# A change to a kernel

A Trainium2 kernel in Tile for eight cores. Each change is traced through the code before it is run; then its result is given, and at the end why.

## The inputs

From the reference program:

~~~python
kernel_name = 'mk_perceiver_d1_seqx_r4_5c6122'
~~~

The reference program's inputs, by name, type and shape, before any split over the cores:

~~~text
x: bfloat16 [8, 64, 256]
ctx_1024: bfloat16 [8, 1601, 256]
L0_xattn_Wq: bfloat16 [256, 256]
L0_xattn_bq: bfloat16 [256]
L0_xattn_Wk: bfloat16 [256, 256]
L0_xattn_bk: bfloat16 [256]
L0_xattn_Wv: bfloat16 [256, 256]
L0_xattn_bv: bfloat16 [256]
L0_xattn_Wo: bfloat16 [256, 256]
L0_xattn_bo: bfloat16 [256]
L0_attn_key: bfloat16 [4, 512, 256]
L0_attn_value: bfloat16 [4, 512, 256]
L0_attn_in_proj_weight: bfloat16 [768, 256]
L0_attn_out_proj_weight: bfloat16 [256, 256]
L0_ffn_Wg: bfloat16 [256, 8]
L0_ffn_bg: bfloat16 [8]
L0_ffn_W1: bfloat16 [8, 256, 1024]
L0_ffn_b1: bfloat16 [8, 1024]
L0_ffn_W2: bfloat16 [8, 1024, 256]
L0_ffn_b2: bfloat16 [8, 256]
~~~

## The kernel

This version passes the check below.

~~~python
from concourse import mybir
import concourse.bass as bass
BF = mybir.dt.bfloat16
F32 = mybir.dt.float32
ACT = mybir.ActivationFunctionType
ALU = mybir.AluOpType
AX = mybir.AxisListType
NK = 1601
NCH = 13
def input_shard_spec():
    b = (("core_a", "core_b", "hbm"), None, None)
    return {"x": b, "ctx_1024": b}
def kernel(tc, ins, outs):
    nc = tc.nc
    out = outs[0]
    with (
        tc.sbuf_pool(name="const", bufs=1) as cp,
        tc.sbuf_pool(name="big", bufs=1) as bp,
        tc.sbuf_pool(name="work", bufs=3) as wp,
        tc.psum_pool(name="ps_s", bufs=4) as ps_s,
        tc.psum_pool(name="ps_a", bufs=1) as ps_a,
        tc.psum_pool(name="ps_m", bufs=3) as ps_m,
    ):
        body(tc, nc, ins, out, cp, bp, wp, ps_s, ps_a, ps_m)
def body(tc, nc, ins, out, cp, bp, wp, ps_s, ps_a, ps_m):
    V, S, P, T, D = nc.vector, nc.scalar, nc.gpsimd, nc.tensor, nc.sync
    x_sb = bp.tile([64, 256], BF, name="x_sb")
    D.dma_start(out=x_sb[:], in_=ins["x"][0])
    def load_w(name, ap, eng):
        t = bp.tile([128, 2, 256], BF, name=name)
        eng.dma_start(out=t[:], in_=ap.rearrange("(c p) i -> p c i", p=128))
        return t
    wk = load_w("wk", ins["L0_xattn_Wk"], S)
    ctx = bp.tile([128, NCH, 256], BF, name="ctx")
    cin = ins["ctx_1024"][0]
    cmain = cin[0:1536].rearrange("(p c) d -> p c d", c=12)
    D.dma_start(out=ctx[:, 0:4], in_=cmain[:, 0:4])
    wq = load_w("wq", ins["L0_xattn_Wq"], S)
    wv = load_w("wv", ins["L0_xattn_Wv"], S)
    D.dma_start(out=ctx[:, 4:8], in_=cmain[:, 4:8])
    D.dma_start(out=ctx[:, 8:12], in_=cmain[:, 8:12])
    D.dma_start(out=ctx[0:65, 12], in_=cin[1536:1601])
    def col(name, ap):
        t = cp.tile([128, 2], BF, name=name)
        with nc.allow_non_contiguous_dma(reason="256 bias values"):
            P.dma_start(out=t[:], in_=ap.rearrange("(c p) -> p c", p=128))
        return t
    bq = col("bq", ins["L0_xattn_bq"])
    bk = col("bk", ins["L0_xattn_bk"])
    bv = col("bv", ins["L0_xattn_bv"])
    bo = cp.tile([1, 256], BF, name="bo")
    P.dma_start(out=bo[:], in_=ins["L0_xattn_bo"].rearrange("(o d) -> o d", o=1))
    wo = load_w("wo", ins["L0_xattn_Wo"], D)
    wi = bp.tile([128, 6, 256], BF, name="wi")
    D.dma_start(out=wi[:], in_=ins["L0_attn_in_proj_weight"].rearrange("(c p) i -> p c i", p=128))
    wo2 = load_w("wo2", ins["L0_attn_out_proj_weight"], D)
    wg = cp.tile([128, 2, 8], BF, name="wg")
    D.dma_start(out=wg[:], in_=ins["L0_ffn_Wg"].rearrange("(c p) e -> p c e", p=128))
    bg = cp.tile([1, 8], BF, name="bg")
    D.dma_start(out=bg[:], in_=ins["L0_ffn_bg"].rearrange("(o d) -> o d", o=1))
    b1 = cp.tile([8, 8, 128], BF, name="b1")
    D.dma_start(out=b1[:], in_=ins["L0_ffn_b1"].rearrange("e (j p) -> j e p", p=128))
    b2 = cp.tile([8, 256], BF, name="b2")
    D.dma_start(out=b2[:], in_=ins["L0_ffn_b2"][:, :])
    w1, w2 = [], []
    for e in range(8):
        a = bp.tile([128, 2, 1024], BF, name=f"w1_{e}")
        D.dma_start(out=a[:], in_=ins["L0_ffn_W1"][e].rearrange("(k p) h -> p k h", p=128))
        w1.append(a)
        a = bp.tile([128, 8, 256], BF, name=f"w2_{e}")
        D.dma_start(out=a[:], in_=ins["L0_ffn_W2"][e].rearrange("(j p) d -> p j d", p=128))
        w2.append(a)
    ident = cp.tile([128, 128], BF, name="ident")
    P.memset(ident[:], 0.0)
    P.affine_select(out=ident[:], in_=ident[:], compare_op=ALU.not_equal, fill=1.0, base=0,
                    pattern=[[-1, 128]], channel_multiplier=1)
    eps = cp.tile([128, 1], F32, name="eps")
    P.memset(eps[:], 1e-5)
    ones = cp.tile([128, 128], BF, name="ones")
    P.memset(ones[:], 1.0)
    S.preload_act_table_set("natural_log_exp_and_others")
    bmask = cp.tile([128, 8, 64], BF, name="bmask")
    P.memset(bmask[:], 1.0)
    P.affine_select(out=bmask[:], in_=bmask[:], compare_op=ALU.is_ge, fill=0.0, base=0,
                    pattern=[[-16, 8], [0, 64]], channel_multiplier=1)
    P.affine_select(out=bmask[:], in_=bmask[:], compare_op=ALU.is_ge, fill=0.0, base=15,
                    pattern=[[16, 8], [0, 64]], channel_multiplier=-1)
    vaug = bp.tile([128, NCH, 16, 17], BF, name="vaug")
    P.memset(vaug[:, :, :, 16:17], 1.0)
    cmask = cp.tile([64, 8, 64], BF, name="cmask")
    P.memset(cmask[:], 0.0)
    P.affine_select(out=cmask[:], in_=cmask[:], compare_op=ALU.is_ge, fill=-1e30, base=0,
                    pattern=[[0, 8], [-1, 64]], channel_multiplier=1)
    blk8 = cp.tile([8, 8, 64], BF, name="blk8")
    P.memset(blk8[:], 0.0)
    P.affine_select(out=blk8[:], in_=blk8[:], compare_op=ALU.not_equal, fill=1.0, base=0,
                    pattern=[[-1, 8], [0, 64]], channel_multiplier=1)
    v2 = bp.tile([128, 16, 17], BF, name="v2")
    P.memset(v2[:], 0.0)
    v2v = v2[:].rearrange("p (g a) d -> p g a d", a=2)
    P.memset(v2v[0:64, :, 0, 16:17], 1.0)
    P.memset(v2v[64:128, :, 1, 16:17], 1.0)
    def bank(dtype=F32, cols=512):
        return ps_m.tile([128, cols], dtype, tag="m", name="mbank")
    def transpose_w(src, oc0, name, cols=None):
        dst = bp.tile([128, 2, 256], BF, name=name)
        ps = bank(BF, 512)
        pv = ps[:].rearrange("p (k o) -> p k o", k=2)
        for k in range(2):
            for oc in range(2):
                T.transpose(pv[:, k, oc * 128:(oc + 1) * 128], src[:, oc0 + oc, k * 128:(k + 1) * 128], ident[:])
        V.tensor_copy(dst[:], pv)
        return dst
    def layernorm(xin, name, dup=1):
        st = wp.tile([64, 6], F32, tag="st", name="st")
        V.bn_stats(st[:], xin)
        mv = wp.tile([64, 2], F32, tag="mv", name="mv")
        V.bn_aggr(mv[:], st[:])
        lv = wp.tile([64, 1], F32, tag="lv", name="lv")
        S.activation(lv[:], mv[:, 1:2], ACT.Ln, bias=eps[0:64])
        rs = wp.tile([64, 1], F32, tag="rs", name="rs")
        S.activation(rs[:], lv[:], ACT.Exp, scale=-0.5)
        xn = wp.tile([64, 256], BF, tag="xn", name="xn")
        V.tensor_scalar(xn[:], xin, mv[:, 0:1], rs[:], op0=ALU.subtract, op1=ALU.mult)
        ps = bank(BF, 128)
        pv = ps[:].rearrange("p (k t) -> p k t", k=2)
        for k in range(2):
            T.transpose(pv[:, k], xn[:, k * 128:(k + 1) * 128], ident[0:64, 0:64])
        xT = bp.tile([128, 2, dup * 64], BF, name=name)
        for i in range(dup):
            V.tensor_copy(xT[:, :, i * 64:(i + 1) * 64], pv)
        return xT
    wkT = transpose_w(wk, 0, "wkT")
    xn1T = layernorm(x_sb[:], "xn1T")
    wqT = transpose_w(wq, 0, "wqT")
    psq = bank(F32, 128)
    pqv = psq[:].rearrange("p (c t) -> p c t", c=2)
    for c in range(2):
        for k in range(2):
            T.matmul(pqv[:, c], wqT[:, k, c * 128:(c + 1) * 128], xn1T[:, k], start=(k == 0), stop=(k == 1))
    qT = bp.tile([128, 2, 64], BF, name="qT")
    qblk = []
    for c in range(2):
        V.tensor_scalar(qT[:, c], pqv[:, c], bq[:, c:c + 1], 0.25, op0=ALU.add, op1=ALU.mult)
        qb = bp.tile([128, 8, 64], BF, name=f"qblk{c}")
        V.tensor_tensor(qb[:], qT[:, c].unsqueeze(1).to_broadcast([128, 8, 64]), bmask[:], op=ALU.mult)
        qblk.append(qb)
    wvT = transpose_w(wv, 0, "wvT")
    ctxT = bp.tile([128, 2, 13 * 128], BF, name="ctxT")
    KT = bp.tile([128, 2, 13 * 128], BF, name="KT")
    bkf = cp.tile([128, 2], F32, name="bkf")
    V.tensor_copy(bkf[:], bk[:])
    acc = ps_a.tile([128, 8, 34], F32, name="acc")
    first = [True]
    def group(chs):
        n = len(chs) * 128 if chs[0] < 12 else 65
        kp = 128 if chs[0] < 12 else 65
        c0 = chs[0] * 128
        ps = bank(BF, 1024)
        pv = ps[:].rearrange("p (k n) -> p k n", k=2)
        for i, ch in enumerate(chs):
            for k in range(2):
                T.transpose(pv[:, k, i * 128:i * 128 + kp], ctx[0:kp, ch, k * 128:(k + 1) * 128], ident[0:kp, 0:kp])
        V.tensor_copy(ctxT[:, :, c0:c0 + n], pv[:, :, 0:n])
        for c in range(2):
            ps = bank()
            for k in range(2):
                T.matmul(ps[:, 0:n], wkT[:, k, c * 128:(c + 1) * 128], ctxT[:, k, c0:c0 + n], start=(k == 0), stop=(k == 1))
            V.tensor_scalar(KT[:, c, c0:c0 + n], ps[:, 0:n], bkf[:, c:c + 1], None, op0=ALU.add)
        for i in range(0, len(chs), 2):
            sub = chs[i:i + 2]
            ps = bank()
            pv = ps[:].rearrange("p (j h d) -> p j h d", j=2, d=16)
            for j, ch in enumerate(sub):
                for k in range(2):
                    T.matmul(ps[0:kp, j * 256:(j + 1) * 256], ctxT[:, k, ch * 128:ch * 128 + kp], wvT[:, k], start=(k == 0), stop=(k == 1))
            V.tensor_copy(vaug[0:kp, sub[0]:sub[0] + len(sub), :, 0:16], pv[0:kp, 0:len(sub)])
    def scores(ch, c):
        kp = 128 if ch < 12 else 65
        ps = ps_s.tile([128, 512], F32, tag="s", name="s")
        T.matmul(ps[0:kp], KT[:, c, ch * 128:ch * 128 + kp], qblk[c][:], start=True, stop=True)
        pt = wp.tile([128, 512], BF, tag="pt", bufs=4, name="pt")
        S.activation(pt[0:kp], ps[0:kp], ACT.Exp)
        for pp in range(4):
            g = c * 4 + pp
            T.matmul(acc[:, g], pt[0:kp, pp * 128:(pp + 1) * 128],
                     vaug[0:kp, ch, 2 * g:2 * g + 2].rearrange("p h d -> p (h d)"),
                     start=first[0], stop=(ch == 12), skip_group_check=True)
            first[0] = False
    for chs in ([0, 1, 2, 3], [4, 5, 6, 7], [8, 9, 10, 11], [12]):
        group(chs)
        for ch in chs:
            for c in range(2):
                scores(ch, c)
    woP = []
    ps = bank(BF, 512)
    pv = ps[:].rearrange("p (a o) -> p a o", a=2)
    woq = bp.tile([128, 2, 2, 8, 16], BF, name="woq")
    P.tensor_copy(woq[:], wo[:].rearrange("p c (g a d) -> p c a g d", a=2, d=16))
    for a in range(2):
        for oc in range(2):
            T.transpose(pv[:, a, oc * 128:(oc + 1) * 128], woq[:, oc, a].rearrange("p g d -> p (g d)"), ident[:])
    woP = bp.tile([128, 2, 256], BF, name="woP")
    V.tensor_copy(woP[:], pv)
    bvb = cp.tile([128, 2, 64], BF, name="bvb")
    bvp = cp.tile([128, 2], BF, name="bvp")
    with nc.allow_non_contiguous_dma(reason="256 bias values"):
        for g in range(8):
            P.dma_start(out=bvp[16 * g:16 * g + 16], in_=ins["L0_xattn_bv"][32 * g:32 * g + 32].rearrange("(a d) -> d a", a=2))
    V.tensor_copy(bvb[:], bvp[:].unsqueeze(2).to_broadcast([128, 2, 64]))
    ps = bank(F32, 256)
    T.matmul(ps[0:64], ones[0:1, 0:64], bo[:], start=True, stop=False)
    for a in range(2):
        T.matmul(ps[0:64], bvb[:, a], woP[:, a], start=False, stop=(a == 1))
    xb = bp.tile([64, 256], F32, name="xb")
    V.tensor_tensor(xb[:], ps[0:64], x_sb[:], op=ALU.add)
    wiqT = transpose_w(wi, 0, "wiqT")
    wikT = transpose_w(wi, 2, "wikT")
    wivT = transpose_w(wi, 4, "wivT")
    wo2T = transpose_w(wo2, 0, "wo2T")
    O = bp.tile([128, 8, 16], BF, name="O")
    rec = wp.tile([128, 8], F32, tag="rec", name="rec")
    for a in range(2):
        r = slice(64 * a, 64 * a + 64)
        V.reciprocal(rec[r], acc[r, :, 17 * a + 16])
        V.tensor_tensor(O[r], acc[r, :, 17 * a:17 * a + 16], rec[r].unsqueeze(2).to_broadcast([64, 8, 16]), op=ALU.mult)
    ps = bank(BF, 128)
    T.transpose(ps[:], O[:].rearrange("p g d -> p (g d)"), ident[:])
    OT = bp.tile([128, 2, 64], BF, name="OT")
    V.tensor_copy(OT[:], ps[:].rearrange("p (a q) -> p a q", a=2))
    ps = bank(F32, 256)
    for a in range(2):
        T.matmul(ps[0:64], OT[:, a], woP[:, a], start=(a == 0), stop=(a == 1))
    x1 = bp.tile([64, 256], F32, name="x1")
    V.tensor_tensor(x1[:], ps[0:64], xb[:], op=ALU.add)
    s2 = ps_s.tile([128, 512], F32, tag="s", name="s2")
    for c in range(2):
        T.matmul(s2[64 * c:64 * c + 64], ident[0:64, 0:64], cmask[:].rearrange("p h k -> p (h k)"), start=True, stop=False)
    xn2T = layernorm(x1[:], "xn2T", 2)
    ps = bank(F32, 256)
    pqk = ps[:].rearrange("p (s c t) -> p s c t", s=2, c=2)
    for s, w in ((1, wikT), (0, wiqT)):
        for c in range(2):
            for k in range(2):
                T.matmul(pqk[:, s, c], w[:, k, c * 128:(c + 1) * 128], xn2T[:, k, 0:64], start=(k == 0), stop=(k == 1))
    psv = bank(F32, 256)
    for k in range(2):
        T.matmul(psv[:], xn2T[:, k], wivT[:, k], start=(k == 0), stop=(k == 1))
    kT2 = wp.tile([128, 2, 64], BF, name="kT2")
    V.tensor_copy(kT2[:], pqk[:, 1])
    qT2 = wp.tile([128, 2, 64], BF, name="qT2")
    S.activation(qT2[:], pqk[:, 0], ACT.Copy, scale=0.25)
    for c in range(2):
        kb = wp.tile([128, 8, 64], BF, tag="kb", name="kb")
        V.tensor_tensor(kb[:], kT2[:, c].unsqueeze(1).to_broadcast([128, 8, 64]), bmask[:], op=ALU.mult)
        T.matmul(s2[64 * c:64 * c + 64], qT2[:, c], kb[:].rearrange("p h k -> p (h k)"), start=False, stop=True)
    pvv = psv[:].rearrange("p (g a d) -> p g a d", a=2, d=16)
    S.activation(v2v[0:64, :, 0, 0:16], pvv[0:64, :, 0], ACT.Copy)
    S.activation(v2v[64:128, :, 1, 0:16], pvv[64:128, :, 1], ACT.Copy)
    s2v = s2[:].rearrange("p (h k) -> p h k", h=8)
    nm = wp.tile([128, 8], F32, name="nm")
    V.tensor_reduce(nm[:], s2v, axis=AX.X, op=ALU.max, negate=True)
    sh = wp.tile([128, 8, 64], F32, name="sh")
    V.tensor_tensor(sh[:], s2v, nm[:].unsqueeze(2).to_broadcast([128, 8, 64]), op=ALU.add)
    p2 = wp.tile([128, 512], BF, name="p2")
    S.activation(p2[:], sh[:].rearrange("p h k -> p (h k)"), ACT.Exp)
    ps = bank(BF, 512)
    pv = ps[:].rearrange("p (g t) -> p g t", g=4)
    for hp in range(4):
        T.transpose(pv[:, hp], p2[:, hp * 128:(hp + 1) * 128], ident[:])
    pT2 = wp.tile([128, 4, 128], BF, name="pT2")
    V.tensor_copy(pT2[:], pv)
    o2 = bank(F32, 272)
    for c in range(2):
        for hp in range(4):
            g = c * 4 + hp
            T.matmul(o2[0:64, g * 34:(g + 1) * 34], pT2[:, hp, c * 64:(c + 1) * 64],
                     v2[:, 2 * g:2 * g + 2].rearrange("p h d -> p (h d)"), start=True, stop=True)
    o2v = o2[0:64].rearrange("p (h d) -> p h d", d=17)
    rec2 = wp.tile([64, 16], F32, name="rec2")
    V.reciprocal(rec2[:], o2v[:, :, 16])
    on2 = wp.tile([64, 16, 16], BF, name="on2")
    V.tensor_tensor(on2[:], o2v[:, :, 0:16], rec2[:].unsqueeze(2).to_broadcast([64, 16, 16]), op=ALU.mult)
    on2f = on2[:].rearrange("p h d -> p (h d)")
    ps = bank(BF, 128)
    pv = ps[:].rearrange("p (k t) -> p k t", k=2)
    for k in range(2):
        T.transpose(pv[:, k], on2f[:, k * 128:(k + 1) * 128], ident[0:64, 0:64])
    oT2 = wp.tile([128, 2, 64], BF, name="oT2")
    V.tensor_copy(oT2[:], pv)
    ps = bank(F32, 256)
    for k in range(2):
        T.matmul(ps[0:64], oT2[:, k], wo2T[:, k], start=(k == 0), stop=(k == 1))
    x2 = bp.tile([64, 256], F32, name="x2")
    V.tensor_tensor(x2[:], ps[0:64], x1[:], op=ALU.add)
    xn3T = layernorm(x2[:], "xn3T")
    hbanks = {}
    def up(e):
        ps = ps_s.tile([128, 512], F32, tag="s", name="h")
        T.matmul(ps[:], b1[:, e], blk8[:].rearrange("p j t -> p (j t)"), start=True, stop=False, skip_group_check=True)
        for j in range(8):
            for k in range(2):
                T.matmul(ps[:, j * 64:(j + 1) * 64], w1[e][:, k, j * 128:(j + 1) * 128], xn3T[:, k],
                         start=False, stop=(k == 1), skip_group_check=True)
        hbanks[e] = ps
    psl = bank(F32, 8)
    T.matmul(psl[0:64], ones[0:1, 0:64], bg[:], start=True, stop=False)
    for k in range(2):
        T.matmul(psl[0:64], xn3T[:, k], wg[:, k], start=False, stop=(k == 1))
    lg = wp.tile([64, 8], F32, name="lg")
    V.tensor_copy(lg[:], psl[0:64])
    m8 = wp.tile([64, 8], F32, name="m8")
    V.max(m8[:], lg[:])
    nm1 = wp.tile([64, 1], F32, name="nm1")
    V.tensor_scalar(nm1[:], m8[:, 0:1], -0.5, None, op0=ALU.mult)
    th = wp.tile([64, 8], F32, name="th")
    S.activation(th[:], lg[:], ACT.Tanh, bias=nm1[:], scale=0.5)
    dn = wp.tile([64, 8], F32, name="dn")
    V.tensor_scalar(dn[:], th[:], -1.0, 1.0, op0=ALU.mult, op1=ALU.add)
    V.reciprocal(dn[:], dn[:])
    ex = wp.tile([64, 8], F32, name="ex")
    sm = wp.tile([64, 1], F32, name="sm")
    V.scalar_tensor_tensor(ex[:], th[:], 1.0, dn[:], op0=ALU.add, op1=ALU.mult, accum_out=sm[:])
    V.reciprocal(sm[:], sm[:])
    sel = wp.tile([64, 8], F32, name="sel")
    V.tensor_scalar(sel[:], lg[:], m8[:, 1:2], sm[:], op0=ALU.is_ge, op1=ALU.mult)
    gt = wp.tile([64, 8], BF, name="gt")
    V.tensor_tensor(gt[:], ex[:], sel[:], op=ALU.mult)
    dg = wp.tile([64, 8, 64], BF, name="dg")
    V.tensor_tensor(dg[:], gt[:].unsqueeze(2).to_broadcast([64, 8, 64]),
                    ident[0:64, 0:64].unsqueeze(1).to_broadcast([64, 8, 64]), op=ALU.mult)
    psg = bank(F32, 512)
    T.matmul(psg[:], ones[0:64, :], dg[:].rearrange("p e t -> p (e t)"), start=True, stop=True)
    gb = wp.tile([128, 8, 64], BF, name="gb")
    V.tensor_copy(gb[:], psg[:].rearrange("p (e t) -> p e t", e=8))
    psgt = bank(BF, 64)
    T.transpose(psgt[0:8], gt[:], ident[0:64, 0:64])
    gT = wp.tile([8, 64], BF, name="gT")
    V.tensor_copy(gT[:], psgt[0:8])
    yps = ps_a.tile([128, 2, 64], F32, tag="acc", name="yps")
    for c in range(2):
        T.matmul(yps[:, c], b2[:, c * 128:(c + 1) * 128], gT[:], start=(c == 0), stop=False, skip_group_check=True)
    def down(e):
        h = wp.tile([128, 8, 64], BF, tag="h", name="h")
        S.activation(h[:].rearrange("p j t -> p (j t)"), hbanks[e][:], ACT.Gelu)
        hg = wp.tile([128, 8, 64], BF, tag="hg", name="hg")
        V.tensor_tensor(hg[:], h[:], gb[:, e].unsqueeze(1).to_broadcast([128, 8, 64]), op=ALU.mult)
        for c in range(2):
            for j in range(8):
                T.matmul(yps[:, c], w2[e][:, j, c * 128:(c + 1) * 128], hg[:, j],
                         start=False, stop=(e == 7 and j == 7), skip_group_check=True)
    up(0)
    up(1)
    for e in range(8):
        if e + 2 < 8:
            up(e + 2)
        down(e)
    yT = wp.tile([128, 2, 64], BF, name="yT")
    V.tensor_copy(yT[:], yps[:])
    ps = bank(BF, 256)
    for c in range(2):
        T.transpose(ps[0:64, c * 128:(c + 1) * 128], yT[:, c], ident[:])
    mine = bp.tile([64, 256], BF, name="mine")
    V.tensor_tensor(mine[:], ps[0:64], x2[:], op=ALU.add)
    every = bp.tile([64, 8, 256], BF, name="every")
    with tc.collective(replica_groups=[list(range(8))], shared_outs=[every[:]], sems=1) as cc:
        (recv,) = cc.sems
        cc.remote_dma_broadcast_einops(every[:], mine[:], remote_sem=recv, repeat="R p f -> S p R f")
        cc.wait_inc(recv, 16, acquire=[every[:]])
    D.dma_start(out=out.rearrange("r p f -> p r f"), in_=every[:])
~~~

## The check

Each version is built for the chip and then run in the instruction-level simulator with its race detector on. The run must end, and the outputs must be finite and agree with the reference within bounds. A version can fail by a data race, a semaphore race, a deadlock, NaN or inf, wrong values, a read of memory that it has not written, or a refusal by the build. The simulator fills memory that was never written with NaN and refuses most reads of bytes that still belong to an earlier tile. Tile gives a tile its slot at its first write; tiles of one tag take their slots in the order in which the code first writes them, while other ready work may be reordered; a deadlock over slots is found when the kernel is built.

## Change 1, to the kernel above

~~~diff
--- before.py
+++ after.py
@@ -5,8 +5,8 @@
 ACT = mybir.ActivationFunctionType
 ALU = mybir.AluOpType
 AX = mybir.AxisListType
-NK = 1601
 NCH = 13
+GROUPS = ([0, 1], [2, 3, 4, 5], [6, 7, 8, 9], [10, 11, 12])
 def input_shard_spec():
     b = (("core_a", "core_b", "hbm"), None, None)
     return {"x": b, "ctx_1024": b}
@@ -22,38 +22,43 @@
         tc.psum_pool(name="ps_m", bufs=3) as ps_m,
     ):
         body(tc, nc, ins, out, cp, bp, wp, ps_s, ps_a, ps_m)
+def kp_of(ch):
+    return 128 if ch < 12 else 65
 def body(tc, nc, ins, out, cp, bp, wp, ps_s, ps_a, ps_m):
     V, S, P, T, D = nc.vector, nc.scalar, nc.gpsimd, nc.tensor, nc.sync
-    x_sb = bp.tile([64, 256], BF, name="x_sb")
-    D.dma_start(out=x_sb[:], in_=ins["x"][0])
     def load_w(name, ap, eng):
         t = bp.tile([128, 2, 256], BF, name=name)
         eng.dma_start(out=t[:], in_=ap.rearrange("(c p) i -> p c i", p=128))
         return t
+    def row(name, ap, n):
+        t = cp.tile([n, 256], BF, name=name)
+        return t
+    x_sb = bp.tile([64, 256], BF, name="x_sb")
+    D.dma_start(out=x_sb[:], in_=ins["x"][0])
     wk = load_w("wk", ins["L0_xattn_Wk"], S)
     ctx = bp.tile([128, NCH, 256], BF, name="ctx")
     cin = ins["ctx_1024"][0]
     cmain = cin[0:1536].rearrange("(p c) d -> p c d", c=12)
-    D.dma_start(out=ctx[:, 0:4], in_=cmain[:, 0:4])
+    D.dma_start(out=ctx[:, 0:2], in_=cmain[:, 0:2])
     wq = load_w("wq", ins["L0_xattn_Wq"], S)
-    wv = load_w("wv", ins["L0_xattn_Wv"], S)
-    D.dma_start(out=ctx[:, 4:8], in_=cmain[:, 4:8])
-    D.dma_start(out=ctx[:, 8:12], in_=cmain[:, 8:12])
+    bq = cp.tile([1, 256], BF, name="bq")
+    S.dma_start(out=bq[:], in_=ins["L0_xattn_bq"].rearrange("(o d) -> o d", o=1))
+    wv = load_w("wv", ins["L0_xattn_Wv"], D)
+    bk = cp.tile([128, 2], BF, name="bk")
+    with nc.allow_non_contiguous_dma(reason="256 bias values"):
+        S.dma_start(out=bk[:], in_=ins["L0_xattn_bk"].rearrange("(c p) -> p c", p=128))
+    D.dma_start(out=ctx[:, 2:6], in_=cmain[:, 2:6])
+    bv = cp.tile([128, 256], BF, name="bv")
+    S.dma_start(out=bv[:], in_=ins["L0_xattn_bv"].rearrange("(o d) -> o d", o=1).to_broadcast([128, 256]))
+    D.dma_start(out=ctx[:, 6:10], in_=cmain[:, 6:10])
+    D.dma_start(out=ctx[:, 10:12], in_=cmain[:, 10:12])
     D.dma_start(out=ctx[0:65, 12], in_=cin[1536:1601])
-    def col(name, ap):
-        t = cp.tile([128, 2], BF, name=name)
-        with nc.allow_non_contiguous_dma(reason="256 bias values"):
-            P.dma_start(out=t[:], in_=ap.rearrange("(c p) -> p c", p=128))
-        return t
-    bq = col("bq", ins["L0_xattn_bq"])
-    bk = col("bk", ins["L0_xattn_bk"])
-    bv = col("bv", ins["L0_xattn_bv"])
-    bo = cp.tile([1, 256], BF, name="bo")
-    P.dma_start(out=bo[:], in_=ins["L0_xattn_bo"].rearrange("(o d) -> o d", o=1))
     wo = load_w("wo", ins["L0_xattn_Wo"], D)
     wi = bp.tile([128, 6, 256], BF, name="wi")
     D.dma_start(out=wi[:], in_=ins["L0_attn_in_proj_weight"].rearrange("(c p) i -> p c i", p=128))
     wo2 = load_w("wo2", ins["L0_attn_out_proj_weight"], D)
+    bo = cp.tile([64, 256], BF, name="bo")
+    D.dma_start(out=bo[:], in_=ins["L0_xattn_bo"].rearrange("(o d) -> o d", o=1).to_broadcast([64, 256]))
     wg = cp.tile([128, 2, 8], BF, name="wg")
     D.dma_start(out=wg[:], in_=ins["L0_ffn_Wg"].rearrange("(c p) e -> p c e", p=128))
     bg = cp.tile([1, 8], BF, name="bg")
@@ -70,46 +75,58 @@
         a = bp.tile([128, 8, 256], BF, name=f"w2_{e}")
         D.dma_start(out=a[:], in_=ins["L0_ffn_W2"][e].rearrange("(j p) d -> p j d", p=128))
         w2.append(a)
+    S.preload_act_table_set("natural_log_exp_and_others")
     ident = cp.tile([128, 128], BF, name="ident")
-    P.memset(ident[:], 0.0)
+    V.memset(ident[:], 0.0)
     P.affine_select(out=ident[:], in_=ident[:], compare_op=ALU.not_equal, fill=1.0, base=0,
                     pattern=[[-1, 128]], channel_multiplier=1)
     eps = cp.tile([128, 1], F32, name="eps")
-    P.memset(eps[:], 1e-5)
+    V.memset(eps[:], 1e-5)
     ones = cp.tile([128, 128], BF, name="ones")
-    P.memset(ones[:], 1.0)
-    S.preload_act_table_set("natural_log_exp_and_others")
+    V.memset(ones[:], 1.0)
     bmask = cp.tile([128, 8, 64], BF, name="bmask")
-    P.memset(bmask[:], 1.0)
+    V.memset(bmask[:], 0.25)
     P.affine_select(out=bmask[:], in_=bmask[:], compare_op=ALU.is_ge, fill=0.0, base=0,
                     pattern=[[-16, 8], [0, 64]], channel_multiplier=1)
     P.affine_select(out=bmask[:], in_=bmask[:], compare_op=ALU.is_ge, fill=0.0, base=15,
                     pattern=[[16, 8], [0, 64]], channel_multiplier=-1)
     vaug = bp.tile([128, NCH, 16, 17], BF, name="vaug")
-    P.memset(vaug[:, :, :, 16:17], 1.0)
+    V.memset(vaug[:, :, :, 16:17], 1.0)
+    pmask = cp.tile([128, 2, 64], BF, name="pmask")
+    P.tensor_tensor(pmask[:], bmask[:, 0:2], bmask[:, 2:4], op=ALU.add)
+    P.tensor_tensor(pmask[:], pmask[:], bmask[:, 4:6], op=ALU.add)
+    P.tensor_tensor(pmask[:], pmask[:], bmask[:, 6:8], op=ALU.add)
+    par = cp.tile([128, 8, 2], F32, name="par")
+    P.memset(par[:], 0.0)
+    P.memset(par[0:64, :, 0:1], 1.0)
+    P.memset(par[64:128, :, 1:2], 1.0)
+    i2 = cp.tile([128, 64], BF, name="i2")
+    P.tensor_tensor(i2[:], ident[:, 0:64], ident[:, 64:128], op=ALU.add)
     cmask = cp.tile([64, 8, 64], BF, name="cmask")
     P.memset(cmask[:], 0.0)
     P.affine_select(out=cmask[:], in_=cmask[:], compare_op=ALU.is_ge, fill=-1e30, base=0,
-                    pattern=[[0, 8], [-1, 64]], channel_multiplier=1)
+                    pattern=[[0, 8], [1, 64]], channel_multiplier=-1)
     blk8 = cp.tile([8, 8, 64], BF, name="blk8")
     P.memset(blk8[:], 0.0)
     P.affine_select(out=blk8[:], in_=blk8[:], compare_op=ALU.not_equal, fill=1.0, base=0,
                     pattern=[[-1, 8], [0, 64]], channel_multiplier=1)
-    v2 = bp.tile([128, 16, 17], BF, name="v2")
-    P.memset(v2[:], 0.0)
-    v2v = v2[:].rearrange("p (g a) d -> p g a d", a=2)
-    P.memset(v2v[0:64, :, 0, 16:17], 1.0)
-    P.memset(v2v[64:128, :, 1, 16:17], 1.0)
+    v2 = bp.tile([128, 8, 17], BF, name="v2")
+    P.memset(v2[:, :, 16:17], 1.0)
     def bank(dtype=F32, cols=512):
         return ps_m.tile([128, cols], dtype, tag="m", name="mbank")
-    def transpose_w(src, oc0, name, cols=None):
+    def copy(eng, o, i):
+        if eng is S:
+            S.activation(o, i, ACT.Copy)
+        else:
+            eng.tensor_copy(o, i)
+    def transpose_w(src, oc0, name, eng):
         dst = bp.tile([128, 2, 256], BF, name=name)
         ps = bank(BF, 512)
         pv = ps[:].rearrange("p (k o) -> p k o", k=2)
         for k in range(2):
             for oc in range(2):
                 T.transpose(pv[:, k, oc * 128:(oc + 1) * 128], src[:, oc0 + oc, k * 128:(k + 1) * 128], ident[:])
-        V.tensor_copy(dst[:], pv)
+        copy(eng, dst[:], pv)
         return dst
     def layernorm(xin, name, dup=1):
         st = wp.tile([64, 6], F32, tag="st", name="st")
@@ -126,187 +143,179 @@
         pv = ps[:].rearrange("p (k t) -> p k t", k=2)
         for k in range(2):
             T.transpose(pv[:, k], xn[:, k * 128:(k + 1) * 128], ident[0:64, 0:64])
-        xT = bp.tile([128, 2, dup * 64], BF, name=name)
-        for i in range(dup):
-            V.tensor_copy(xT[:, :, i * 64:(i + 1) * 64], pv)
-        return xT
-    wkT = transpose_w(wk, 0, "wkT")
-    xn1T = layernorm(x_sb[:], "xn1T")
-    wqT = transpose_w(wq, 0, "wqT")
+        xT = bp.tile([128, 2, dup, 64], BF, name=name)
+        V.tensor_copy(xT[:], pv.unsqueeze(2).to_broadcast([128, 2, dup, 64]))
+        return xT, rs
+    def attn_out(a, wT, resid, name):
+        rm = wp.tile([128, 16], F32, tag="rm", name="rm")
+        V.reciprocal(rm[:], a[:, :, 16])
+        V.tensor_tensor(rm[:], rm[:], par[:].rearrange("p g a -> p (g a)"), op=ALU.mult)
+        o = wp.tile([128, 16, 16], BF, tag="o", name="o")
+        V.tensor_tensor(o[:], a[:, :, 0:16], rm[:].unsqueeze(2).to_broadcast([128, 16, 16]), op=ALU.mult)
+        of = o[:].rearrange("p h d -> p (h d)")
+        ps = bank(F32, 128)
+        pv = ps[:].rearrange("p (c q) -> p c q", c=2)
+        for c in range(2):
+            T.matmul(pv[:, c], of[:, c * 128:(c + 1) * 128], i2[:], start=True, stop=True)
+        oT = wp.tile([128, 2, 64], BF, tag="oT", name="oT")
+        V.tensor_copy(oT[:], pv)
+        ps = bank(F32, 256)
+        for c in range(2):
+            T.matmul(ps[0:64], oT[:, c], wT[:, c], start=(c == 0), stop=(c == 1))
+        y = bp.tile([64, 256], F32, name=name)
+        V.tensor_tensor(y[:], ps[0:64], resid, op=ALU.add)
+        return y
+    wkT = transpose_w(wk, 0, "wkT", V)
+    xn1T, _ = layernorm(x_sb[:], "xn1T")
+    wqT = transpose_w(wq, 0, "wqT", V)
     psq = bank(F32, 128)
     pqv = psq[:].rearrange("p (c t) -> p c t", c=2)
     for c in range(2):
-        for k in range(2):
-            T.matmul(pqv[:, c], wqT[:, k, c * 128:(c + 1) * 128], xn1T[:, k], start=(k == 0), stop=(k == 1))
+        T.matmul(pqv[:, c], bq[:, c * 128:(c + 1) * 128], ones[0:1, 0:64], start=True, stop=False)
+        for k in range(2):
+            T.matmul(pqv[:, c], wqT[:, k, c * 128:(c + 1) * 128], xn1T[:, k, 0], start=False, stop=(k == 1))
     qT = bp.tile([128, 2, 64], BF, name="qT")
+    V.tensor_copy(qT[:], pqv)
     qblk = []
     for c in range(2):
-        V.tensor_scalar(qT[:, c], pqv[:, c], bq[:, c:c + 1], 0.25, op0=ALU.add, op1=ALU.mult)
         qb = bp.tile([128, 8, 64], BF, name=f"qblk{c}")
-        V.tensor_tensor(qb[:], qT[:, c].unsqueeze(1).to_broadcast([128, 8, 64]), bmask[:], op=ALU.mult)
+        (V, P)[c].tensor_tensor(qb[:], qT[:, c].unsqueeze(1).to_broadcast([128, 8, 64]), bmask[:], op=ALU.mult)
         qblk.append(qb)
-    wvT = transpose_w(wv, 0, "wvT")
     ctxT = bp.tile([128, 2, 13 * 128], BF, name="ctxT")
     KT = bp.tile([128, 2, 13 * 128], BF, name="KT")
     bkf = cp.tile([128, 2], F32, name="bkf")
     V.tensor_copy(bkf[:], bk[:])
-    acc = ps_a.tile([128, 8, 34], F32, name="acc")
-    first = [True]
-    def group(chs):
-        n = len(chs) * 128 if chs[0] < 12 else 65
-        kp = 128 if chs[0] < 12 else 65
-        c0 = chs[0] * 128
+    acc = ps_a.tile([128, 16, 17], F32, tag="acc", name="acc")
+    state = {"first": True}
+    def g_transpose(chs):
+        n = sum(kp_of(c) for c in chs)
         ps = bank(BF, 1024)
         pv = ps[:].rearrange("p (k n) -> p k n", k=2)
         for i, ch in enumerate(chs):
+            kp = kp_of(ch)
             for k in range(2):
                 T.transpose(pv[:, k, i * 128:i * 128 + kp], ctx[0:kp, ch, k * 128:(k + 1) * 128], ident[0:kp, 0:kp])
+        c0 = chs[0] * 128
         V.tensor_copy(ctxT[:, :, c0:c0 + n], pv[:, :, 0:n])
+    def g_keys(chs):
+        n = sum(kp_of(c) for c in chs)
+        c0 = chs[0] * 128
         for c in range(2):
             ps = bank()
             for k in range(2):
                 T.matmul(ps[:, 0:n], wkT[:, k, c * 128:(c + 1) * 128], ctxT[:, k, c0:c0 + n], start=(k == 0), stop=(k == 1))
             V.tensor_scalar(KT[:, c, c0:c0 + n], ps[:, 0:n], bkf[:, c:c + 1], None, op0=ALU.add)
-        for i in range(0, len(chs), 2):
+    def g_values(chs):
+        i = 0
+        while i < len(chs):
             sub = chs[i:i + 2]
+            if sub[-1] == 12 and len(sub) == 2:
+                sub = sub[:1]
+            kp = kp_of(sub[0])
             ps = bank()
             pv = ps[:].rearrange("p (j h d) -> p j h d", j=2, d=16)
             for j, ch in enumerate(sub):
                 for k in range(2):
                     T.matmul(ps[0:kp, j * 256:(j + 1) * 256], ctxT[:, k, ch * 128:ch * 128 + kp], wvT[:, k], start=(k == 0), stop=(k == 1))
-            V.tensor_copy(vaug[0:kp, sub[0]:sub[0] + len(sub), :, 0:16], pv[0:kp, 0:len(sub)])
+            m = len(sub)
+            V.tensor_tensor(vaug[0:kp, sub[0]:sub[0] + m, :, 0:16], pv[0:kp, 0:m],
+                            bv[0:kp].rearrange("p (h d) -> p h d", d=16).unsqueeze(1).to_broadcast([kp, m, 16, 16]), op=ALU.add)
+            i += m
     def scores(ch, c):
-        kp = 128 if ch < 12 else 65
+        kp = kp_of(ch)
         ps = ps_s.tile([128, 512], F32, tag="s", name="s")
-        T.matmul(ps[0:kp], KT[:, c, ch * 128:ch * 128 + kp], qblk[c][:], start=True, stop=True)
-        pt = wp.tile([128, 512], BF, tag="pt", bufs=4, name="pt")
+        T.matmul(ps[0:kp], KT[:, c, ch * 128:ch * 128 + kp], qblk[c][:].rearrange("p h q -> p (h q)"), start=True, stop=True)
+        pt = wp.tile([128, 512], BF, tag="pt", bufs=6, name="pt")
         S.activation(pt[0:kp], ps[0:kp], ACT.Exp)
         for pp in range(4):
             g = c * 4 + pp
-            T.matmul(acc[:, g], pt[0:kp, pp * 128:(pp + 1) * 128],
+            T.matmul(acc[:, 2 * g:2 * g + 2].rearrange("p h d -> p (h d)"), pt[0:kp, pp * 128:(pp + 1) * 128],
                      vaug[0:kp, ch, 2 * g:2 * g + 2].rearrange("p h d -> p (h d)"),
-                     start=first[0], stop=(ch == 12), skip_group_check=True)
-            first[0] = False
-    for chs in ([0, 1, 2, 3], [4, 5, 6, 7], [8, 9, 10, 11], [12]):
-        group(chs)
-        for ch in chs:
-            for c in range(2):
-                scores(ch, c)
-    woP = []
-    ps = bank(BF, 512)
-    pv = ps[:].rearrange("p (a o) -> p a o", a=2)
-    woq = bp.tile([128, 2, 2, 8, 16], BF, name="woq")
-    P.tensor_copy(woq[:], wo[:].rearrange("p c (g a d) -> p c a g d", a=2, d=16))
-    for a in range(2):
-        for oc in range(2):
-            T.transpose(pv[:, a, oc * 128:(oc + 1) * 128], woq[:, oc, a].rearrange("p g d -> p (g d)"), ident[:])
-    woP = bp.tile([128, 2, 256], BF, name="woP")
-    V.tensor_copy(woP[:], pv)
-    bvb = cp.tile([128, 2, 64], BF, name="bvb")
-    bvp = cp.tile([128, 2], BF, name="bvp")
-    with nc.allow_non_contiguous_dma(reason="256 bias values"):
-        for g in range(8):
-            P.dma_start(out=bvp[16 * g:16 * g + 16], in_=ins["L0_xattn_bv"][32 * g:32 * g + 32].rearrange("(a d) -> d a", a=2))
-    V.tensor_copy(bvb[:], bvp[:].unsqueeze(2).to_broadcast([128, 2, 64]))
-    ps = bank(F32, 256)
-    T.matmul(ps[0:64], ones[0:1, 0:64], bo[:], start=True, stop=False)
-    for a in range(2):
-        T.matmul(ps[0:64], bvb[:, a], woP[:, a], start=False, stop=(a == 1))
-    xb = bp.tile([64, 256], F32, name="xb")
-    V.tensor_tensor(xb[:], ps[0:64], x_sb[:], op=ALU.add)
-    wiqT = transpose_w(wi, 0, "wiqT")
-    wikT = transpose_w(wi, 2, "wikT")
-    wivT = transpose_w(wi, 4, "wivT")
-    wo2T = transpose_w(wo2, 0, "wo2T")
-    O = bp.tile([128, 8, 16], BF, name="O")
-    rec = wp.tile([128, 8], F32, tag="rec", name="rec")
-    for a in range(2):
-        r = slice(64 * a, 64 * a + 64)
-        V.reciprocal(rec[r], acc[r, :, 17 * a + 16])
-        V.tensor_tensor(O[r], acc[r, :, 17 * a:17 * a + 16], rec[r].unsqueeze(2).to_broadcast([64, 8, 16]), op=ALU.mult)
-    ps = bank(BF, 128)
-    T.transpose(ps[:], O[:].rearrange("p g d -> p (g d)"), ident[:])
-    OT = bp.tile([128, 2, 64], BF, name="OT")
-    V.tensor_copy(OT[:], ps[:].rearrange("p (a q) -> p a q", a=2))
-    ps = bank(F32, 256)
-    for a in range(2):
-        T.matmul(ps[0:64], OT[:, a], woP[:, a], start=(a == 0), stop=(a == 1))
-    x1 = bp.tile([64, 256], F32, name="x1")
-    V.tensor_tensor(x1[:], ps[0:64], xb[:], op=ALU.add)
+                     start=state["first"], stop=(ch == 12), skip_group_check=True)
+            state["first"] = False
+    g_transpose(GROUPS[0])
+    g_keys(GROUPS[0])
+    wvT = transpose_w(wv, 0, "wvT", V)
+    g_values(GROUPS[0])
+    for gi, chs in enumerate(GROUPS):
+        nxt = GROUPS[gi + 1] if gi + 1 < len(GROUPS) else None
+        steps = [(ch, c) for ch in chs for c in range(2)]
+        work = [lambda: g_transpose(nxt), lambda: g_keys(nxt), lambda: g_values(nxt)] if nxt else []
+        for i, st in enumerate(steps):
+            if work:
+                work.pop(0)()
+            scores(*st)
+            if gi == 2 and i == 5:
+                woT = transpose_w(wo, 0, "woT", V)
+                xb = bp.tile([64, 256], F32, name="xb")
+                P.tensor_tensor(xb[:], x_sb[:], bo[:], op=ALU.add)
+    wikT = transpose_w(wi, 2, "wikT", S)
+    wiqT = transpose_w(wi, 0, "wiqT", S)
+    wivT = transpose_w(wi, 4, "wivT", S)
+    wo2T = transpose_w(wo2, 0, "wo2T", S)
+    x1 = attn_out(acc, woT, xb[:], "x1")
     s2 = ps_s.tile([128, 512], F32, tag="s", name="s2")
     for c in range(2):
-        T.matmul(s2[64 * c:64 * c + 64], ident[0:64, 0:64], cmask[:].rearrange("p h k -> p (h k)"), start=True, stop=False)
-    xn2T = layernorm(x1[:], "xn2T", 2)
-    ps = bank(F32, 256)
-    pqk = ps[:].rearrange("p (s c t) -> p s c t", s=2, c=2)
-    for s, w in ((1, wikT), (0, wiqT)):
-        for c in range(2):
-            for k in range(2):
-                T.matmul(pqk[:, s, c], w[:, k, c * 128:(c + 1) * 128], xn2T[:, k, 0:64], start=(k == 0), stop=(k == 1))
+        T.matmul(s2[64 * c:64 * c + 64], ident[0:64, 0:64], cmask[:].rearrange("p h k -> p (h k)"), start=True, stop=False,
+                 skip_group_check=True)
+    xn2T, _ = layernorm(x1[:], "xn2T", 2)
+    psk = bank(F32, 128)
+    pk = psk[:].rearrange("p (c t) -> p c t", c=2)
+    psq = bank(F32, 128)
+    pq = psq[:].rearrange("p (c t) -> p c t", c=2)
+    for c in range(2):
+        for k in range(2):
+            T.matmul(pq[:, c], wiqT[:, k, c * 128:(c + 1) * 128], xn2T[:, k, 0], start=(k == 0), stop=(k == 1))
+    for c in range(2):
+        for k in range(2):
+            T.matmul(pk[:, c], wikT[:, k, c * 128:(c + 1) * 128], xn2T[:, k, 0], start=(k == 0), stop=(k == 1))
     psv = bank(F32, 256)
     for k in range(2):
-        T.matmul(psv[:], xn2T[:, k], wivT[:, k], start=(k == 0), stop=(k == 1))
+        T.matmul(psv[:], xn2T[:, k].rearrange("p i t -> p (i t)"), wivT[:, k], start=(k == 0), stop=(k == 1))
+    qb2 = wp.tile([128, 2, 2, 64], BF, name="qb2")
+    V.tensor_tensor(qb2[:], pq.unsqueeze(2).to_broadcast([128, 2, 2, 64]), pmask[:].unsqueeze(1).to_broadcast([128, 2, 2, 64]), op=ALU.mult)
     kT2 = wp.tile([128, 2, 64], BF, name="kT2")
-    V.tensor_copy(kT2[:], pqk[:, 1])
-    qT2 = wp.tile([128, 2, 64], BF, name="qT2")
-    S.activation(qT2[:], pqk[:, 0], ACT.Copy, scale=0.25)
-    for c in range(2):
-        kb = wp.tile([128, 8, 64], BF, tag="kb", name="kb")
-        V.tensor_tensor(kb[:], kT2[:, c].unsqueeze(1).to_broadcast([128, 8, 64]), bmask[:], op=ALU.mult)
-        T.matmul(s2[64 * c:64 * c + 64], qT2[:, c], kb[:].rearrange("p h k -> p (h k)"), start=False, stop=True)
-    pvv = psv[:].rearrange("p (g a d) -> p g a d", a=2, d=16)
-    S.activation(v2v[0:64, :, 0, 0:16], pvv[0:64, :, 0], ACT.Copy)
-    S.activation(v2v[64:128, :, 1, 0:16], pvv[64:128, :, 1], ACT.Copy)
-    s2v = s2[:].rearrange("p (h k) -> p h k", h=8)
-    nm = wp.tile([128, 8], F32, name="nm")
-    V.tensor_reduce(nm[:], s2v, axis=AX.X, op=ALU.max, negate=True)
-    sh = wp.tile([128, 8, 64], F32, name="sh")
-    V.tensor_tensor(sh[:], s2v, nm[:].unsqueeze(2).to_broadcast([128, 8, 64]), op=ALU.add)
+    S.activation(kT2[:], pk, ACT.Copy)
+    for c in range(2):
+        for g in range(4):
+            T.matmul(s2[64 * c:64 * c + 64, g * 128:(g + 1) * 128], kT2[32 * g:32 * g + 32, c],
+                     qb2[32 * g:32 * g + 32, c].rearrange("p a q -> p (a q)"), start=False, stop=True, skip_group_check=True)
+    pvv = psv[:].rearrange("p (c h d) -> p c h d", c=2, d=16)
+    V.tensor_copy(v2[0:64, :, 0:16], pvv[0:64, 0])
+    V.tensor_copy(v2[64:128, :, 0:16], pvv[64:128, 1])
     p2 = wp.tile([128, 512], BF, name="p2")
-    S.activation(p2[:], sh[:].rearrange("p h k -> p (h k)"), ACT.Exp)
-    ps = bank(BF, 512)
-    pv = ps[:].rearrange("p (g t) -> p g t", g=4)
-    for hp in range(4):
-        T.transpose(pv[:, hp], p2[:, hp * 128:(hp + 1) * 128], ident[:])
-    pT2 = wp.tile([128, 4, 128], BF, name="pT2")
-    V.tensor_copy(pT2[:], pv)
-    o2 = bank(F32, 272)
+    S.activation(p2[:], s2[:], ACT.Exp)
+    acc2 = bank(F32, 272)
+    a2 = acc2[:].rearrange("p (h d) -> p h d", d=17)
     for c in range(2):
         for hp in range(4):
-            g = c * 4 + hp
-            T.matmul(o2[0:64, g * 34:(g + 1) * 34], pT2[:, hp, c * 64:(c + 1) * 64],
-                     v2[:, 2 * g:2 * g + 2].rearrange("p h d -> p (h d)"), start=True, stop=True)
-    o2v = o2[0:64].rearrange("p (h d) -> p h d", d=17)
-    rec2 = wp.tile([64, 16], F32, name="rec2")
-    V.reciprocal(rec2[:], o2v[:, :, 16])
-    on2 = wp.tile([64, 16, 16], BF, name="on2")
-    V.tensor_tensor(on2[:], o2v[:, :, 0:16], rec2[:].unsqueeze(2).to_broadcast([64, 16, 16]), op=ALU.mult)
-    on2f = on2[:].rearrange("p h d -> p (h d)")
-    ps = bank(BF, 128)
-    pv = ps[:].rearrange("p (k t) -> p k t", k=2)
-    for k in range(2):
-        T.transpose(pv[:, k], on2f[:, k * 128:(k + 1) * 128], ident[0:64, 0:64])
-    oT2 = wp.tile([128, 2, 64], BF, name="oT2")
-    V.tensor_copy(oT2[:], pv)
-    ps = bank(F32, 256)
-    for k in range(2):
-        T.matmul(ps[0:64], oT2[:, k], wo2T[:, k], start=(k == 0), stop=(k == 1))
-    x2 = bp.tile([64, 256], F32, name="x2")
-    V.tensor_tensor(x2[:], ps[0:64], x1[:], op=ALU.add)
-    xn3T = layernorm(x2[:], "xn3T")
+            g = 4 * c + hp
+            T.matmul(acc2[:, g * 34:(g + 1) * 34], p2[64 * c:64 * c + 64, hp * 128:(hp + 1) * 128],
+                     v2[64 * c:64 * c + 64, 2 * hp:2 * hp + 2].rearrange("p h d -> p (h d)"), start=True, stop=True)
+    x2 = attn_out(a2, wo2T, x1[:], "x2")
     hbanks = {}
+    def bias(e):
+        hbanks[e] = ps_s.tile([128, 512], F32, tag="s", name="h")
+        T.matmul(hbanks[e][:], b1[:, e], blk8[:].rearrange("p j t -> p (j t)"), start=True, stop=False, skip_group_check=True)
+    bias(0)
+    bias(1)
+    bias(2)
+    xn3T, rs3 = layernorm(x2[:], "xn3T")
+    dummy = wp.tile([64, 1], F32, name="dummy")
+    S.activation(dummy[:], rs3[:], ACT.Gelu)
     def up(e):
-        ps = ps_s.tile([128, 512], F32, tag="s", name="h")
-        T.matmul(ps[:], b1[:, e], blk8[:].rearrange("p j t -> p (j t)"), start=True, stop=False, skip_group_check=True)
+        if e not in hbanks:
+            bias(e)
+        ps = hbanks[e]
         for j in range(8):
             for k in range(2):
-                T.matmul(ps[:, j * 64:(j + 1) * 64], w1[e][:, k, j * 128:(j + 1) * 128], xn3T[:, k],
+                T.matmul(ps[:, j * 64:(j + 1) * 64], w1[e][:, k, j * 128:(j + 1) * 128], xn3T[:, k, 0],
                          start=False, stop=(k == 1), skip_group_check=True)
-        hbanks[e] = ps
     psl = bank(F32, 8)
     T.matmul(psl[0:64], ones[0:1, 0:64], bg[:], start=True, stop=False)
     for k in range(2):
-        T.matmul(psl[0:64], xn3T[:, k], wg[:, k], start=False, stop=(k == 1))
+        T.matmul(psl[0:64], xn3T[:, k, 0], wg[:, k], start=False, stop=(k == 1))
+    up(0)
     lg = wp.tile([64, 8], F32, name="lg")
     V.tensor_copy(lg[:], psl[0:64])
     m8 = wp.tile([64, 8], F32, name="m8")
@@ -349,11 +358,11 @@
             for j in range(8):
                 T.matmul(yps[:, c], w2[e][:, j, c * 128:(c + 1) * 128], hg[:, j],
                          start=False, stop=(e == 7 and j == 7), skip_group_check=True)
-    up(0)
     up(1)
+    up(2)
     for e in range(8):
-        if e + 2 < 8:
-            up(e + 2)
+        if e + 3 < 8:
+            up(e + 3)
         down(e)
     yT = wp.tile([128, 2, 64], BF, name="yT")
     V.tensor_copy(yT[:], yps[:])
~~~

### Trace

1. The hunks, in diff order:
 - Constants: `NK` goes, `GROUPS` has groups of 2, 4, 4 and 3 chunks; `kp_of` is new.
 - Loads: `ctx` split at 2, 6, 10, 12. `bq` is a [1,256] row, `bv` and `bo` are broadcast over partitions, `row` is defined and never called.
 - Constants in SBUF: memsets move to the Vector engine, `bmask` holds 0.25, and `pmask`, `par`, `i2` are new. `cmask` is flipped, `v2` is [128,8,17].
 - Helpers: `copy`, `transpose_w(eng)`, `layernorm` with a 4-D output, `attn_out`.
 - First attention: bias through matmul, `acc` is [128,16,17] tag "acc", group work is interleaved with scores.
 - Second attention: transposed scores in `s2` (tag "s"), `psk`/`psq`/`psv` and `acc2` (tag "m").
 - Feed-forward: `bias(e)` early, lookahead three.

2. Chunk indices. Group 0: n=256, c0=0. Group 1: n=512, c0=256. Last: n=128+128+65=321, c0=1280, ending at 1601, inside 13*128=1664. The `k` halves of the transpose bank lie 512 elements apart, so 2 x 512 x 2 B = 2048 B fills one bank. In `g_values([10,11,12])` the first `sub` is [10,11] with kp 128, then i=2 gives [12] with kp 65. Could the lambdas see a later `nxt`? Group 0 has 4 steps and pops 3 lambdas at steps 0 to 2, within the same iteration; the last has `work = []`. So group 1's ctxT, KT and vaug are written before its scores. The indices hold.

3. Numerics of the first attention. `bq` is added by a K=1 matmul with `start=True`, then two with `start=False`; c=0 completes before c=1's start clears the bits. The factor 0.25 comes back through `bmask`. `bv` now goes into vaug columns 0:16, and column 16 stays 1.0. `acc` pair g holds 34 columns: row half a belongs to head 2g+a, and the other half is a finite cross product. Does `V.reciprocal(rm[:], a[:, :, 16])` meet a zero? Column 16 is a sum of exps for every row, hence positive; `par` then zeroes the wrong half. `i2` has a 1 where p mod 64 = q, so the matmul with `of` folds both halves into oT[feature, q]. This equals the transposed output.

4. Numerics of the second attention. `s2[64c+key, g*128 + a*64 + q]` takes features 32g..32g+31, that is heads 2g and 2g+1. `pmask[p,a]` sums bmask heads a, a+2, a+4, a+6, so it is 0.25 where (p//16)%2 = a. The mask keeps where -p+q >= 0, meaning key <= query, right for the transposed layout. Without a max, masked entries become exp(-1e30)=0 and the diagonal survives, so no sum is zero. `v2[64c+key, h]` takes `pvv[.., c]`, and `psv` has both halves because of dup=2. Values close.

5. Slots. Tag "m", 3 slots: psq, psk, psv are first written in that order and released by qb2, kT2 and the v2 copies, none of which needs a later bank. `acc2` takes a freed slot. Tag "s", 4 slots: s2 plus h0, h1, h2; `bias(3)` needs the slot of s2, released by the Exp into p2. `bias(4)` at e=1 needs h0, whose Gelu is in `down(0)`, written earlier. `yps` waits for `acc`, which attn_out reads much earlier. No cycle appears.

6. Operand legality. New Pool work (`pmask`, `par`, `i2`, qblk1, `xb`) has SBUF operands only. Vector work with a PSUM input (`qb2`, vaug, `o`) has a single one. Two-SBUF-input Vector operations start in matching partitions. Start partitions 0/32/64/96 for the operands of `kT2[32 * g:32 * g + 32, c]` are positions that the Trainium skill's TensorE page names. Nothing refuses here by those rules.

7. TensorE tile positions, first place: `T.matmul(s2[64 * c:64 * c + 64, g * 128:(g + 1) * 128], kT2[32 * g:32 * g + 32, c], ... start=False`. For c=0: g=0 contracts partitions 0-31 (row tile 0), g=1 32-63, g=2 64-95, g=3 96-127. All four write partitions 0-63 of one bank: 512 fp32 columns are 2048 B, a whole bank. Columns 0-127, 128-255, 256-383 and 384-511 are disjoint, yet bank and quadrants 0 and 1 are shared. Is the issue order enough? The TensorE page says matmuls in distinct row groups run concurrently, with starts about 4 ns apart; each streams 128 columns, over 50 ns, so they overlap. Its PSUM page says different row tiles may not access one bank at the same time and that software must synchronise; two such writes into one bank x quadrant raise the collision error. Disjoint columns do not help.

8. Does anything between them order them? All four depend on the same `kT2` and `qb2`, are ready together, and stand consecutively on one engine. Semaphores that Tile generates between two of these TensorE instructions on one bank are not to be expected: Tile leaves such a pair to queue order, which is enough except across row tiles. `skip_group_check=True` concerns accumulation groups and adds no wait. No line closes the question.

9. Second place: `acc2` matmuls contract `p2[64 * c:64 * c + 64, ...]`. hp=3 of c=0 uses rows 0-63, hp=0 of c=1 uses rows 64-127, and both write all 128 partitions of the bank of `acc2` (272 x 4 = 1088 B). Same shape of conflict, at the boundary c=0 to c=1.

10. Older mixed sizes: the mask matmul (K=64, rows 0-63) and K=1 or K=8 bias matmuls start at row 0 and so share row group 0 with the K=128 ones that follow. `i2` matmuls contract all 128 rows. These bring no disjoint row tiles.

11. Weighing: arithmetic, slots, indices and first writes hold. The four-way row-tile writes into `s2` are unordered on every schedule and come before those into `acc2`. The forecast is a PSUM bank conflict at the second attention's score matmuls, reported as a race; the remaining doubt is whether the run flags disjoint columns.

Verdict before the run: it fails with a data race (chance of passing: 17 in 100).

### Result

The version failed with a data race.

~~~text
concourse.bass_interp.WorkerRaceCondition: Worker process crashed during simulation: 1 (exit code 1), 2 (exit code 1), 3 (exit code 1), 4 (exit code 1), 5 (exit code 1), 6 (exit code 1), 7 (exit code 1), 8 (exit code 1)
Worker 1 raised bass_rust.PsumBankConflict: PSUM bank conflict (core 0): PE WRITE(s2_638) and the earlier PE WRITE(s2_638) both use PSUM bank 2, partitions 0-31, and nothing orders them: the earlier instruction is PE instruction #520 and engine PE is only synchronized with PE instructions through #514. PSUM collision: two Tensor Engine matmuls from different row tiles (stationary operands at SBUF partitions 0 and 32, tiling mode 32x64) write the same PSUM bank quadrant (partitions 0-63 and 0-63) without ordering. The PE array runs different row tiles of one tiling mode concurrently; on trn2 th [cut]
Prior Instruction I-673 :  PE Matmult wait:S[DVE_88]>=45 out=[dt.float32@s2_638_set:[[512, 64], [1, 128]]] in=[dt.bfloat16@qb2_669_set:[[256, 32], [1, 128]], dt.bfloat16@kT2_671_set:[[128, 32], [1, 64]]] start_tensor_calc=False stop_tensor_calc=True tile_size=(32, 64) tile_position=(0, 0) ldweights=False  layer=timed_kernel
Current Instruction I-674 :  PE Matmult out=[dt.float32@s2_638_set+128:[[512, 64], [1, 128]]] in=[dt.bfloat16@qb2_669_set+8192:[[256, 32], [1, 128]], dt.bfloat16@kT2_671_set+4096:[[128, 32], [1, 64]]] start_tensor_calc=False stop_tensor_calc=True tile_size=(32, 64) tile_position=(32, 0) ldweights=False  layer=timed_kernel
Prior Instruction Traceback:
File "kernel.py", line 24, in kernel
body(tc, nc, ins, out, cp, bp, wp, ps_s, ps_a, ps_m)
File "kernel.py", line 281, in body
T.matmul(s2[64 * c:64 * c + 64, g * 128:(g + 1) * 128], kT2[32 * g:32 * g + 32, c],
~~~

## Trying a fix

Step 7 found it: I-673 (g=0) and I-674 (g=1, column offset 128), stationary `kT2` at partitions 0 and 32, both write `s2_638` in PSUM bank 2; only instructions through #514 are synchronized, so #520 is unordered. The message is cut. Step 9's `acc2` slip is mended too.

~~~diff
--- before.py
+++ after.py
@@ -93,8 +93,4 @@
     vaug = bp.tile([128, NCH, 16, 17], BF, name="vaug")
     V.memset(vaug[:, :, :, 16:17], 1.0)
-    pmask = cp.tile([128, 2, 64], BF, name="pmask")
-    P.tensor_tensor(pmask[:], bmask[:, 0:2], bmask[:, 2:4], op=ALU.add)
-    P.tensor_tensor(pmask[:], pmask[:], bmask[:, 4:6], op=ALU.add)
-    P.tensor_tensor(pmask[:], pmask[:], bmask[:, 6:8], op=ALU.add)
     par = cp.tile([128, 8, 2], F32, name="par")
     P.memset(par[:], 0.0)
@@ -111,6 +107,8 @@
     P.affine_select(out=blk8[:], in_=blk8[:], compare_op=ALU.not_equal, fill=1.0, base=0,
                     pattern=[[-1, 8], [0, 64]], channel_multiplier=1)
-    v2 = bp.tile([128, 8, 17], BF, name="v2")
-    P.memset(v2[:, :, 16:17], 1.0)
+    v2 = bp.tile([128, 16, 17], BF, name="v2")
+    P.memset(v2[:], 0.0)
+    P.memset(v2[0:64, 0:8, 16:17], 1.0)
+    P.memset(v2[64:128, 8:16, 16:17], 1.0)
     def bank(dtype=F32, cols=512):
         return ps_m.tile([128, cols], dtype, tag="m", name="mbank")
@@ -273,15 +271,15 @@
     for k in range(2):
         T.matmul(psv[:], xn2T[:, k].rearrange("p i t -> p (i t)"), wivT[:, k], start=(k == 0), stop=(k == 1))
-    qb2 = wp.tile([128, 2, 2, 64], BF, name="qb2")
-    V.tensor_tensor(qb2[:], pq.unsqueeze(2).to_broadcast([128, 2, 2, 64]), pmask[:].unsqueeze(1).to_broadcast([128, 2, 2, 64]), op=ALU.mult)
+    qb2 = wp.tile([128, 2, 8, 64], BF, name="qb2")
+    for c in range(2):
+        V.tensor_tensor(qb2[:, c], pq[:, c].unsqueeze(1).to_broadcast([128, 8, 64]), bmask[:], op=ALU.mult)
     kT2 = wp.tile([128, 2, 64], BF, name="kT2")
     S.activation(kT2[:], pk, ACT.Copy)
     for c in range(2):
-        for g in range(4):
-            T.matmul(s2[64 * c:64 * c + 64, g * 128:(g + 1) * 128], kT2[32 * g:32 * g + 32, c],
-                     qb2[32 * g:32 * g + 32, c].rearrange("p a q -> p (a q)"), start=False, stop=True, skip_group_check=True)
+        T.matmul(s2[64 * c:64 * c + 64], kT2[:, c],
+                 qb2[:, c].rearrange("p h q -> p (h q)"), start=False, stop=True, skip_group_check=True)
     pvv = psv[:].rearrange("p (c h d) -> p c h d", c=2, d=16)
-    V.tensor_copy(v2[0:64, :, 0:16], pvv[0:64, 0])
-    V.tensor_copy(v2[64:128, :, 0:16], pvv[64:128, 1])
+    V.tensor_copy(v2[0:64, 0:8, 0:16], pvv[0:64, 0])
+    V.tensor_copy(v2[64:128, 8:16, 0:16], pvv[64:128, 1])
     p2 = wp.tile([128, 512], BF, name="p2")
     S.activation(p2[:], s2[:], ACT.Exp)
@@ -291,6 +289,6 @@
         for hp in range(4):
             g = 4 * c + hp
-            T.matmul(acc2[:, g * 34:(g + 1) * 34], p2[64 * c:64 * c + 64, hp * 128:(hp + 1) * 128],
-                     v2[64 * c:64 * c + 64, 2 * hp:2 * hp + 2].rearrange("p h d -> p (h d)"), start=True, stop=True)
+            T.matmul(acc2[:, g * 34:(g + 1) * 34], p2[:, hp * 128:(hp + 1) * 128],
+                     v2[:, 2 * g:2 * g + 2].rearrange("p h d -> p (h d)"), start=True, stop=True)
     x2 = attn_out(a2, wo2T, x1[:], "x2")
     hbanks = {}
~~~

Score and `acc2` matmuls now contract all 128 partitions, so no disjoint row tiles share a bank. The zeros of `bmask` and `v2` remove foreign heads; the query scale stays 0.25. `qb2` grows to 2048 B per partition in each of 3 slots, a small risk. The mask matmuls before them keep their K=64 form, as in the passing kernel. A later fault hidden behind the first is the main doubt. Chance of passing: 85 in 100.

The patched version passed the check.

The run confirms that the patched version builds, ends and agrees with the reference; it was not run on a chip. The patch cures the fault: the score matmuls into `s2` and the matmuls into `acc2` contract all 128 partitions, and the mask matmuls into `s2` keep rows 0-63, which the score matmuls also use, so neither bank has disjoint row tiles. It gives up `pmask` and the 32- and 64-row slices, and keeps the transposed scores without a max. The `acc2` hunks were not tested alone, so their need is not proven by a run.

## Why change 1 failed

The rule is on the Trainium skill's PSUM page: matmuls from different row tiles may not write one bank and quadrant at the same time, and software must order them. Before the change, the score matmuls took all 128 rows of `qT2[:, c]` against a masked `kb`, and the output matmuls all 128 rows of `pT2` against a zero-padded `v2`.

A run on a chip would be harmed: that page measured error 1004 for such writes at four or more fp32 columns per matmul; here there are 128.

The trace in hindsight. The forecast was right, by the true cause. Step 7 decided it, with step 8 finding no order between the matmuls; the message settles the doubt about disjoint columns. Step 8 relied partly on what Tile was expected to emit; I-674, printed without a wait, bears it out.

The printed code contradicts a detail of step 10. In the bank of `s2` the mask matmul (rows 0-63) is followed by the K=32 score matmuls, not by K=128 ones, and those of g=2 and g=3 contract rows 64-127, which are disjoint from its rows. The verdict did not rest on that detail. In the patched version the scores do contract 128 rows there.

Step 9's second conflict, in `acc2` between hp=3 of c=0 and hp=0 of c=1, was never reached by the failing run, and the patch removed it before it could show. The patched version's pass bears out the numerics and slots that it shares with the failing version; the `pmask` scores and the 64-row `acc2` sums were replaced.

To carry over. When a change splits a contraction into slices of 32 or 64 partitions at different start partitions, check that matmuls from different row tiles of one tiling mode do not write the same PSUM bank and quadrant without an order; disjoint columns are not enough.
